# A change to a kernel

A Trainium2 kernel in raw Bass. Each change is traced through the code before it is run; then its result is given, and at the end why.

## The inputs

From the reference program:

~~~python
kernel_name = 'mk_hybrid_d1_jaxref_r8_5ee010'
~~~

The reference program's inputs, by name, type and shape:

~~~text
L0_attn_a_tokens: float32 [8, 256, 128]
L0_attn_a_Wq: float32 [128, 256]
L0_attn_a_Wkv: float32 [128, 1280]
L0_attn_a_Wout: float32 [1024, 128]
L0_attn_b_W: float32 [32, 128]
L0_attn_b_b: float32 [32]
L0_ffn_gate_w: float32 [32, 128]
L0_ffn_expert_gate: float32 [32, 64, 128]
L0_ffn_expert_up: float32 [32, 64, 128]
L0_ffn_expert_down: float32 [32, 128, 64]
L0_ffn_shared_gate_w: float32 [64, 128]
L0_ffn_shared_up_w: float32 [64, 128]
L0_ffn_shared_down_w: float32 [128, 64]
~~~

## The kernel

This version passes the check below. Parts that the changes do not touch are left out, as marked.

~~~python
from contextlib import ExitStack
import numpy as np
import concourse.bass as bass
from concourse import mybir
F32 = mybir.dt.float32
F32R = mybir.dt.float32r
I32 = mybir.dt.int32
ALU = mybir.AluOpType
ACT = mybir.ActivationFunctionType
AX = mybir.AxisListType
P = 128
B, L, D = 8, 256, 128
T = B * L
NT = T // P
H, DK, DV = 16, 16, 64
SLOT = 32
HG = P // SLOT
NG = H // HG
NS = B * NG
E, I, TOPK, NGRP, TOPG = 32, 64, 8, 8, 4
# ... lines 21 to 33 left out
QK = H * DK
WQ_G, WK_G, W_QK, W_V = 0, NG * P, 2 * NG * P, 2 * NG * P + 2 * QK
WA = W_V + H * DV
WG0, WU0, WD0, WS0 = 0, NE * P, 2 * NE * P, 3 * NE * P
WF = WS0 + P
WSD = WF
PIECES = 32
# ... lines 41 to 57 left out
def attention_turns(turns):
    order = [("xT", 0)]
    def coming(n, *names):
# ... lines 61 to 82 stand in the diff
def expert_turns(turns):
    for u in range(NU + 1):
        if u + 1 < NU:
            turns.add(MB, "px", u + 1)
            turns.add(MB, "pl", u + 1)
# ... lines 88 to 99 left out
    at, last = {}, {}
# ... lines 101 to 106 left out
def after(engine, semaphore, count):
    if count <= 0:
        return
    engine.wait_ge(semaphore, count)
def hybrid_layer(nc, x_in, wa_in, wo_in, wb_in, bb_in, gw_in, wf_in, sd_in, band, wdram, out):
# ... lines 112 to 115 left out
    with ExitStack() as ctx:
        def sb(name, shape, dt=F32):
            return ctx.enter_context(nc.sbuf_tensor(name, shape, dt))
# ... lines 119 to 130 left out
        wfh = sb("wfh", [P, WF + P], F32R)
        wfl = sb("wfl", [P, WF + P], F32R)
# ... lines 133 to 143 left out
        xnp = sb("xnp", [P, CT, P])
# ... lines 145 to 162 left out
        PS = ctx.enter_context(nc.psum_tensor("PS", [P, 8, 512], F32))
        Z = Sems(ctx, nc, "full0 full5 full6 full7 free0 free5 free6 free7")
        ld = Sems(ctx, nc, "in_x0 in_x in_wv in_wq in_wo in_wf0 in_wf1 in_sd in_gw in_wb in_bb zeroed")
        cs = Sems(ctx, nc, "id0 id half rid rbit low ind0 ind rm rf sel fpad zero sel1 sdz wah wal wfh wfl sdh sdl shz")
        A = Sems(ctx, nc, "stats mv ve rstd xn xTh vraw sqv n2v n2q nm rr vi vc vp qkh S relu a av Oc sqO "
                          "sr n th nmx rec f1 ff fhi f")
        F = Sems(ctx, nc, "p_stats p_mv p_ve p_nm p_rstd p_sh p_xn p_x32 p_xl p_th p_sc p_gs p_g8 p_gr p_gm p_gsel p_ms p_m8 p_mr "
                          "p_ws p_wsel p_winv p_comb wput bc0 bc1 bc2 bc3 G U silu t h hh hl dn oT")
        M = Sems(ctx, nc, "m_stats m_mv m_ve m_nm m_rstd m_sh m_xn m_mx m_ls m_e m_es m_er m_w m_put m_get m_bs2")
        fin_out = ctx.enter_context(nc.semaphore("out_written"))
        def full(*job):
            bank, k = turns.at[job]
            return Z(f"full{bank}"), k
        def freed(*job):
            bank, k = turns.at[job]
            return Z(f"free{bank}"), k
        def bank_of(*job):
            return turns.at[job][0]
        def free_of(*job):
            return Z(f"free{turns.at[job][0]}")
        with ExitStack() as att:
            def ab(name, shape, dt=F32):
# ... lines 185 to 193 stand in the diff
            qkh = ab("qkh", [P, NG, 2 * L], F32R)
            ql = ab("ql", [P, NG, L], F32R)
            kst = ab("kst", [P, NG, L], F32R)
            rl = ab("rl", [P, 2, 2, 2 * L])
            aT = ab("aT", [P, 2, HG, 2 * L])
            Osb = ab("Osb", [P, 2, NG, 2 * L])
            sqO = ab("sqO", [P, NG, 2 * L])
            OTs = ab("OTs", [P, NG, 2 * L])
            n2T = ab("n2T", [P, L])
            n2 = ab("n2", [P, 3, 2, 3 * H])
            nm = ab("nm", [P, 3, 2, 3 * H])
            rr = ab("rr", [P, 3, 2, 2 * H])
            vi = ab("vi", [P, 2, H])
            vc = ab("vc", [P, 2, H])
            n2o = ab("n2o", [P, 2, H])
            sr = ab("sr", [P, 2, H])
            nn = ab("nn", [P, 2, H])
            nmx = ab("nmx", [P, 2, H])
            rec = ab("rec", [P, 2, H])
            f1 = ab("f1", [P, 2, H])
# ... lines 214 to 224 stand in the diff
                return rest.enter_context(nc.sbuf_tensor(name, shape, dt))
            wbc0 = rb("wbc0", [P, NE, CH])
            sil = rb("sil", [P, 2, CH])
# ... lines 228 to 261 left out
            return X[:, tile * D:(tile + n) * D]
        def pair(u, p):
            return u * NP + p
# ... lines 265 to 272 stand in the diff
            sp.dma_start(wb[:, :], wb_in).then_inc(ld("in_wb"), 16)
            sp.dma_start(bb[:, :], bb_in.partition_broadcast(P)).then_inc(ld("in_bb"), 16)
            sp.dma_start(sdr[:, :], sd_in).then_inc(ld("in_sd"), 16)
            def weight_piece(k):
                after(sp, cs("wfl"), k - 1)
                sp.dma_start(wfs[:, k % 2, :], wf_in[:, k * PC:(k + 1) * PC]).then_inc(ld(f"in_wf{k % 2}"), 16)
            weight_piece(0)
            weight_piece(1)
            sp.wait_ge(cs("zero"), 1)
            for t in range(NT):
                sp.dma_start(band_rows[:, t, :], zero[:, :]).then_inc(ld("zeroed"), 16)
            for k in range(2, PIECES):
                weight_piece(k)
            def spread_weights(u):
                sp.wait_ge(*freed("pc", u))
                for k in range(4):
                    after(sp, F(f"bc{k}"), 32 * (u - 1))
                sp.dma_start(wdram[u % 2, :, :], wTs[:, :]).then_inc(F("wput"), 16)
# ... lines 291 to 301 stand in the diff
            def store(c):
                sp.wait_ge(*freed("fo", NC + c))
                sp.dma_start(out_tiles[:, c * CT:(c + 1) * CT, :],
# ... lines 305 to 312 left out
            sp.wait_ge(fin_out, 16 * NC)
        @block.gpsimd
        def _(pool):
# ... lines 316 to 348 left out
            def output_norms(q):
# ... lines 350 to 354 left out
                g.tensor_tensor(nn[:, :, :], sr[:, :, :], rr[:, q % 3, :, 0:H], ALU.mult).then_inc(A("n"), 1)
# ... lines 356 to 365 left out
            def prep_low(u):
                pool.wait_ge(*freed("px", u))
                g.tensor_tensor(fxl[u % 2][:, :], x32[:, :], fxh[u % 2][:, :].bitcast(F32), ALU.subtract).then_inc(F("p_xl"), 1)
# ... lines 369 to 372 left out
            for b in range(B):
                if b + 2 < B:
                    inverse_deviation(b + 2)
                if b:
                    output_norms(b - 1)
                if b + 1 < B:
# ... lines 379 to 386 stand in the diff
                after(pool, M("m_xn"), CT * c)
                g.tensor_scalar(mve[:, :], mmv[:, :, 1], LN_EPS, None, ALU.add).then_inc(M("m_ve"), 1)
                g.tensor_scalar(mnmean[:, :], mmv[:, :, 0], -1.0, None, ALU.mult).then_inc(M("m_nm"), 1)
# ... lines 390 to 394 left out
            def hidden_low(u, p):
                n = pair(u, p)
                pool.wait_ge(F("hh"), n + 1)
                if p < NE:
                    after(pool, F("dn"), n - RING + 1)
                    g.tensor_tensor(hl[:, n % RING, :], hb[:, n % RING, :], hh[:, n % RING, :].bitcast(F32),
                                    ALU.subtract).then_inc(F("hl"), 1)
                else:
                    after(pool, F("dn"), pair(u - 1, NE) + 1)
                    g.tensor_tensor(hls[0:I, :], hb[0:I, n % RING, :], hhs[0:I, :].bitcast(F32),
                                    ALU.subtract).then_inc(F("hl"), 1)
# ... lines 406 to 415 left out
                        mix_deviation(u - 1)
                    if p == 13 and u + 2 < NU:
                        prep_deviation(u + 2)
# ... lines 419 to 431 stand in the diff
                s.activation(v[:, n % 2, t, k * 512:(k + 1) * 512], PS[:, bank_of("v", n, t, k), :],
                             ACT.Copy).then_inc(free_of("v", n, t, k), 1)
            def square_values(n, t):
                act.wait_ge(*freed("v", n, t, 0))
                act.wait_ge(*freed("v", n, t, 1))
                after(act, A("n2v"), 2 * n + t)
# ... lines 438 to 445 stand in the diff
                s.activation(qkh[:, g, :], PS[:, bank_of("g", n, g), :], ACT.Copy).then_inc(A("qkh"), 1)
            def relu(i):
                if i >= NS:
                    return
                for f in range(2):
                    act.wait_ge(A("S"), 2 * i + f + 1)
                    after(act, A("a"), 2 * (i - 1) + f + 1)
                    s.activation(rl[:, f, :, :], PS[:, S0 + 2 * f:S0 + 2 * f + 2, :], ACT.Relu).then_inc(A("relu"), 1)
            def keep_output(i):
                b, g = divmod(i, NG)
                act.wait_ge(A("av"), i + 1)
                if b >= 2:
                    act.wait_ge(*freed("F", b - 2, g))
                s.activation(Osb[:, b % 2, g, :], PS[:, O0, :], ACT.Copy).then_inc(A("Oc"), 1)
                if b >= 1:
                    act.wait_ge(*full("nb", b - 1))
                s.activation(sqO[:, g, :], PS[:, O0, :], ACT.Square).then_inc(A("sqO"), 1)
            def keep_norms(q):
                act.wait_ge(*full("nb", q))
                if q:
                    act.wait_ge(*full("nt", q - 1))
                s.activation(n2T[:, :], PS[:, bank_of("nb", q), 0:L], ACT.Copy).then_inc(free_of("nb", q), 1)
            def keep_factors(q):
                act.wait_ge(*full("ft", q))
                if q:
                    act.wait_ge(*full("F", q - 1, NG - 1))
                s.activation(FT[:, :], PS[:, bank_of("ft", q), 0:L], ACT.Copy).then_inc(free_of("ft", q), 1)
            def tanh_norms(q):
                act.wait_ge(A("n"), q + 1)
                s.activation(th[:, :, :], nn[:, :, :], ACT.Tanh).then_inc(A("th"), 1)
            def weight_high(k):
                act.wait_ge(ld(f"in_wf{k % 2}"), 16 * (k // 2 + 1))
# ... lines 478 to 484 stand in the diff
            def prep_tokens(u):
                act.wait_ge(*full("px", u))
                after(act, F("p_xl"), u)
                if u:
                    act.wait_ge(*full("pl", u - 1))
                s.activation(x32[:, :], PS[:, bank_of("px", u), :], ACT.Copy).then_inc(F("p_x32"), 1)
                s.activation(fxh[u % 2][:, :], PS[:, bank_of("px", u), :], ACT.Copy).then_inc(free_of("px", u), 1)
            def prep_scores(u):
                act.wait_ge(*full("pl", u))
                s.activation(th0[:, :], PS[:, bank_of("pl", u), 0:CT * E], ACT.Tanh, scale=0.5).then_inc(free_of("pl", u), 1)
                act.wait_ge(*freed("pl", u))
                after(act, F("p_ms"), u)
                s.activation(sc[:, :], th0[:, :], ACT.Copy, bias=0.5, scale=0.5).then_inc(F("p_sc"), 1)
            def prep_weights(u):
                act.wait_ge(*full("pc", u))
# ... lines 500 to 521 stand in the diff
                keep_output(NG * b)
                if more:
                    keep_values(n, 0, 0)
# ... lines 525 to 527 left out
                weight_high(NG * b)
                relu(NG * b + 2)
                if more:
# ... lines 531 to 569 stand in the diff
                rows = P if p < NE else I
                after(act, F("h"), n - 1)
                s.activation(sil[0:rows, n % 2, :], PS[0:rows, G0 + n % 2, :], ACT.Silu).then_inc(F("silu"), 1)
            def hidden_high(u, p):
                n = pair(u, p)
                act.wait_ge(F("h"), n + 1)
                if p < NE:
                    after(act, F("dn"), n - RING + 1)
                    s.activation(hh[:, n % RING, :], hb[:, n % RING, :], ACT.Copy).then_inc(F("hh"), 1)
                else:
                    after(act, F("dn"), pair(u - 1, NE) + 1)
                    s.activation(hhs[0:I, :], hb[0:I, n % RING, :], ACT.Copy).then_inc(F("hh"), 1)
            def keep_sum(u):
                act.wait_ge(F("dn"), pair(u, NE) + 1)
                if u:
                    act.wait_ge(*full("fo", u - 1))
                s.activation(oT[:, :], PS[:, D0, :], ACT.Copy).then_inc(F("oT"), 1)
            def mix_normalise(c):
                act.wait_ge(M("m_sh"), c + 1)
                if c >= 2:
                    act.wait_ge(*full("mo", c - 2))
# ... lines 591 to 663 left out
        def _(dve):
            v_ = nc.vector
            dve.wait_ge(cs("rid"), 1)
            v_.tensor_scalar(rowbit[:, :], rowid[:, :], DK, None, ALU.bitwise_and).then_inc(cs("rbit"), 1)
            dve.wait_ge(cs("rbit"), 1)
            v_.tensor_scalar(lowrows[:, :], rowbit[:, :], -1.0 / DK, None, ALU.mult).then_inc(cs("low"), 1)
# ... lines 670 to 676 left out
            def token_stats(r):
                if r == 1:
                    dve.wait_ge(ld("in_x"), 16)
# ... lines 680 to 685 left out
            def normalise(r):
                dve.wait_ge(A("rstd"), r + 1)
                if r:
                    dve.wait_ge(*full("xT", r - 1))
                for t in range(2):
                    v_.tensor_scalar(xnA[:, t, :], Xt(2 * r + t), mvA[:, t, 0:1], rsA[:, t:t + 1],
# ... lines 692 to 698 stand in the diff
                v_.tensor_reduce(n2[:, n % 3, t, 2 * H:3 * H], sqv[:, :].rearrange("p (h d) -> p h d", d=DV),
# ... lines 700 to 706 stand in the diff
                dve.wait_ge(A("n2q"), 2 * n + t + 1)
                v_.tensor_scalar(nm[:, n % 3, t, :], n2[:, n % 3, t, :], NORM_EPS * NORM_EPS, None, ALU.max).then_inc(A("nm"), 1)
                dve.wait_ge(A("nm"), 2 * n + t + 1)
                v_.reciprocal(rr[:, n % 3, t, :], nm[:, n % 3, t, 0:2 * H]).then_inc(A("rr"), 1)
            def group_low(n, g):
                bank = bank_of("g", n, g)
                dve.wait_ge(A("qkh"), NG * n + g + 1)
                v_.tensor_tensor(ql[:, g, :], PS[:, bank, 0:L], qkh[:, g, 0:L].bitcast(F32), ALU.subtract)
                v_.scalar_tensor_tensor(kst[:, g, :], qkh[:, g, L:2 * L].bitcast(F32), lowrows[:, 0:1],
                                        PS[:, bank, L:2 * L], ALU.mult, ALU.add).then_inc(free_of("g", n, g), 1)
            def squares(i):
                if i >= NS:
                    return
                for f in range(2):
                    dve.wait_ge(A("relu"), 2 * i + f + 1)
                    after(dve, A("av"), i - 1)
                    v_.scalar_tensor_tensor(aT[:, i % 2, 2 * f:2 * f + 2, :], PS[:, S0 + 2 * f:S0 + 2 * f + 2, :], 0.0,
                                            rl[:, f, :, :], ALU.max, ALU.mult).then_inc(A("a"), 1)
            def gather_norms(q):
                dve.wait_ge(*full("nt", q))
                after(dve, A("sr"), q)
                n2i = PS[:, bank_of("nt", q), 0:2 * P].rearrange("p (i c x) -> p i c x", i=2, c=NG)
                v_.tensor_copy(n2o[:, :, :].rearrange("p i (c x) -> p i c x", c=NG), n2i[:, :, :, 0:HG]).then_inc(
                    free_of("nt", q), 1)
            def output_factors(q):
# ... lines 732 to 745 left out
                high, low = slots[:, :, :, 0:HG], slots[:, :, :, HG:2 * HG]
# ... lines 747 to 749 left out
            def scale_output(q, g):
                dve.wait_ge(*full("F", q, g))
                if q:
                    dve.wait_ge(*full("y", q - 1, 1))
                dve.wait_ge(A("Oc"), NG * q + g + 1)
                v_.tensor_tensor(OTs[:, g, :], Osb[:, q % 2, g, :], PS[:, bank_of("F", q, g), :],
                                 ALU.mult).then_inc(free_of("F", q, g), 1)
            def add_attention(q, it):
                dve.wait_ge(*full("y", q, it))
                v_.tensor_tensor(Xt(2 * q + it), Xt(2 * q + it), PS[:, bank_of("y", q, it), 0:P], ALU.add).then_inc(
                    free_of("y", q, it), 1)
            def weight_low(k):
                dve.wait_ge(cs("wfh"), k + 1)
                v_.tensor_tensor(wfl[:, k * PC:(k + 1) * PC], wfs[:, k % 2, :], wfh[:, k * PC:(k + 1) * PC].bitcast(F32),
                                 ALU.subtract).then_inc(cs("wfl"), 1)
            def prep_stats(u):
                if u < NC:
                    dve.wait_ge(*freed("y", 2 * u + 1, 1))
                else:
                    dve.wait_ge(*freed("mo", u - NC))
                for t in range(CT):
                    v_.bn_stats(stats[:, t, :], Xt((u % NC) * CT + t)).then_inc(F("p_stats"), 1)
                after(dve, F("p_sh"), u)
                dve.wait_ge(F("p_stats"), CT * (u + 1))
                for t in range(CT):
                    v_.bn_aggr(mv[:, t, :], stats[:, t, :]).then_inc(F("p_mv"), 1)
            def group_scores(u):
                dve.wait_ge(F("p_sc"), u + 1)
                v_.tensor_reduce(gs[:, :, 0:NGRP], sc[:, :].rearrange("p (t g e) -> p t g e", t=CT, e=EPG), AX.X,
                                 ALU.add).then_inc(F("p_gs"), 1)
                dve.wait_ge(F("p_gs"), u + 1)
                for t in range(CT):
                    v_.max(g8[:, t, :], gs[:, t, 0:NGRP]).then_inc(F("p_g8"), 1)
            def choose_groups(u):
                dve.wait_ge(F("p_g8"), CT * (u + 1))
                v_.tensor_copy(gr[:, :, 0:TOPG], g8[:, :, 0:TOPG]).then_inc(F("p_gr"), 1)
                dve.wait_ge(F("p_gr"), u + 1)
                for t in range(CT):
                    v_.match_replace(gm[:, t, :], gr[:, t, :], gs[:, t, :], -1.0).then_inc(F("p_gm"), 1)
            def mask_scores(u):
# ... lines 790 to 799 left out
            def choose_experts(u):
                dve.wait_ge(F("p_m8"), CT * (u + 1))
                for t in range(CT):
                    v_.match_replace(mr[:, t, :], m8[:, t, :], ms[:, t, :], 0.0).then_inc(F("p_mr"), 1)
                v_.tensor_reduce(ws[:, :], m8[:, :, :], AX.X, ALU.add).then_inc(F("p_ws"), 1)
            def combine(u):
                dve.wait_ge(F("p_mr"), CT * (u + 1))
                v_.tensor_tensor(wsel[:, :, :], ms[:, :, :], mr[:, :, :], ALU.subtract).then_inc(F("p_wsel"), 1)
# ... lines 808 to 811 left out
                if u:
                    dve.wait_ge(*full("pc", u - 1))
# ... lines 814 to 820 left out
            v_.memset(wfl[I:P, WSD:WSD + P].bitcast(F32), 0.0).then_inc(cs("sdz"), 1)
            dve.wait_ge(ld("in_x0"), 16)
# ... lines 823 to 902 stand in the diff
                if p < NE:
                    bank = up_bank[u, p][0]
# ... lines 905 to 908 left out
                    after(dve, F("hl"), n - RING + 1)
# ... lines 910 to 914 left out
            def add_experts(u):
                c = u % NC
                dve.wait_ge(*full("fo", u))
                v_.tensor_tensor(Xt(c * CT, CT), Xt(c * CT, CT), PS[:, bank_of("fo", u), :], ALU.add).then_inc(
                    free_of("fo", u), 1)
            def mix_stats(c):
                dve.wait_ge(*freed("fo", c))
# ... lines 922 to 927 left out
            def mix_logits(c):
# ... lines 929 to 935 left out
                v_.tensor_tensor(ls[:, :, :], lb[:, :, :], mx[:, :].unsqueeze(2).to_broadcast([P, CT, K]),
                                 ALU.subtract).then_inc(M("m_ls"), 1)
# ... lines 938 to 946 left out
            def mix_halo(c):
                dve.wait_ge(*full("mu", c))
                if c:
                    dve.wait_ge(*full("mo", c - 1))
                v_.tensor_copy(bs2[:, :, :], PS[0:K, bank_of("mu", c), 0:CT // 2 * P].rearrange("p (t l) -> p t l", l=P)).then_inc(
                    free_of("mu", c), 1)
            def add_mix(c):
                dve.wait_ge(*full("mo", c))
                v_.tensor_tensor(Xt(c * CT, CT), Xt(c * CT, CT), PS[:, bank_of("mo", c), :], ALU.add).then_inc(
                    free_of("mo", c), 1)
            for u in range(NU):
                first = u == 0
                for p in range(NP):
                    hidden(u, p)
                    if first:
                        if p == 0:
# ... lines 963 to 969 stand in the diff
                        if p == 8:
                            scale_output(B - 1, 0)
                            scale_output(B - 1, 1)
# ... lines 973 to 979 stand in the diff
                    if 2 <= u < NC + 2:
                        if p == 0:
# ... lines 982 to 1007 left out
        def _(pe):
            def mm(o, w, m, start, stop):
                return nc.tensor.matmul(o, w, m, start=start, stop=stop)
            def split3(o, wh_, wl_, mh_, ml_, start=True, stop=True):
                mm(o, wh_, mh_, start, False)
                mm(o, wh_, ml_, False, False)
                return mm(o, wl_, mh_, False, stop)
            filled = {MB: 0, W2: 0, W0: 0, W1: 0}
            def turn(*job):
# ... lines 1017 to 1019 left out
                after(pe, Z(f"free{bank}"), k - 1)
                return bank, Z(f"full{bank}")
            def transpose_tokens(n):
                pe.wait_ge(A("xn"), 2 * (n + 1))
                bank, done = turn("xT", n)
                for t in range(2):
                    last = nc.tensor.transpose(PS[:, bank, t * P:(t + 1) * P], xnA[:, t, :], ident[:, :])
# ... lines 1027 to 1033 stand in the diff
            def pairs(n, t):
                bank, done = turn("qk", n, t)
                by_token(n, t, W_QK, bank).then_inc(done, 1)
            def group(n, g):
                bank, done = turn("g", n, g)
# ... lines 1039 to 1045 stand in the diff
                    return
                b, g = divmod(i, NG)
                pe.wait_ge(*freed("g", b, g))
                after(pe, A("a"), 2 * i)
# ... lines 1050 to 1078 left out
            def transpose_norms(q):
                pe.wait_ge(*freed("nb", q))
                bank, done = turn("nt", q)
                for it in range(2):
                    last = nc.tensor.transpose(PS[:, bank, it * P:(it + 1) * P], n2T[:, it * P:(it + 1) * P], ident[:, :])
                last.then_inc(done, 1)
# ... lines 1085 to 1090 left out
            def spread_factors(q, g):
                pe.wait_ge(*freed("ft", q))
                bank, done = turn("F", q, g)
                rows = slice(SLOT * g, SLOT * (g + 1))
                for s in range(2):
                    last = mm(PS[:, bank, s * L:(s + 1) * L], sel[rows, s, :], FT[rows, :], True, True)
                last.then_inc(done, 1)
            def project(q, it):
                for g in range(NG):
                    pe.wait_ge(*freed("F", q, g))
                bank, done = turn("y", q, it)
                nk = H * DV // P
                for k in range(nk):
                    last = mm(PS[:, bank, 0:P], OTs[:, k // 2, (k % 2) * L + it * P:(k % 2) * L + (it + 1) * P], wout[:, k, :],
                              k == 0, k == nk - 1)
                last.then_inc(done, 1)
            def prep_transpose(u):
                pe.wait_ge(F("p_xn"), CT * (u + 1))
                bank, done = turn("px", u)
                for t in range(CT):
                    last = nc.tensor.transpose(PS[:, bank, t * P:(t + 1) * P], xnp[:, t, :], ident[:, :])
                last.then_inc(done, 1)
            def prep_logits(u):
                pe.wait_ge(F("p_x32"), u + 1)
                bank, done = turn("pl", u)
                for t in range(CT):
                    last = mm(PS[:, bank, t * E:(t + 1) * E], x32[:, t * P:(t + 1) * P], gw[:, :], True, True)
                last.then_inc(done, 1)
            def prep_combine(u):
                pe.wait_ge(F("p_comb"), u + 1)
                bank, done = turn("pc", u)
                for t in range(CT):
                    last = nc.tensor.transpose(PS[0:E, bank, t * P:(t + 1) * P], comb[:, t, :], ident[:, :])
# ... lines 1124 to 1140 stand in the diff
            pe.wait_ge(ld("in_gw"), 16)
            for b in range(B):
# ... lines 1143 to 1148 stand in the diff
                    pairs(n, 1)
                attend(NG * b)
                if more:
                    values(n, 0, 0)
                    values(n, 0, 1)
# ... lines 1154 to 1191 stand in the diff
                after(pe, F("silu"), n - 1)
                if n >= 2 and (n - 2) % NP == NE:
                    pe.wait_ge(F("h"), n - 1)
                if p == NE:
                    cols = slice(WS0, WS0 + P)
                    split3(PS[:, G0 + n % 2, :], wfh[:, cols], wfl[:, cols], xh_, xl_).then_inc(F("G"), 1)
                    return
                cols = slice(WG0 + p * P, WG0 + (p + 1) * P)
                split3(PS[:, G0 + n % 2, :], wfh[:, cols], wfl[:, cols], xh_, xl_).then_inc(F("G"), 1)
# ... lines 1201 to 1203 left out
                if u == 0 and p == 1:
                    pe.wait_ge(A("sqO"), NS)
                if bank == W0 and used is None:
                    pe.wait_ge(Z(f"free{W0}"), turns.count[W0])
                cols = slice(WU0 + p * P, WU0 + (p + 1) * P)
                split3(PS[:, bank, :], wfh[:, cols], wfl[:, cols], xh_, xl_).then_inc(F("U"), 1)
            def down(u, p):
# ... lines 1211 to 1216 left out
                if p < NE:
                    cols = slice(WD0 + p * P, WD0 + (p + 1) * P)
                    split3(PS[:, D0, :], wfh[:, cols], wfl[:, cols], hh[:, n % RING, :], hl[:, n % RING, :],
                           start=p == 0, stop=False).then_inc(F("dn"), 1)
                else:
                    cols = slice(WSD, WSD + P)
# ... lines 1223 to 1253 left out
            def mix_apply(c):
                pe.wait_ge(*freed("mb", c))
                pe.wait_ge(*freed("mu", c))
# ... lines 1257 to 1263 left out
            pe.wait_ge(A("a"), 2 * NS)
            pe.wait_ge(cs("wfl"), PIECES)
            pe.wait_ge(cs("sdl"), 1)
            pe.wait_ge(cs("sdz"), 2)
            pe.wait_ge(ld("in_wb"), 16)
            for u in range(NU):
                pe.wait_ge(F("p_xl"), u + 1)
                first = u == 0
                for p in range(NP):
# ... lines 1273 to 1276 left out
                        pe.wait_ge(cs("shz"), 2)
                    gate_up(u, p)
                    if p == LAG:
# ... lines 1280 to 1290 stand in the diff
                        if p == 8:
                            spread_factors(B - 1, 0)
                            spread_factors(B - 1, 1)
                        if p == 9:
                            spread_factors(B - 1, 2)
                            spread_factors(B - 1, 3)
# ... lines 1297 to 1322 left out
def layout(L0_attn_a_tokens, L0_attn_a_Wq, L0_attn_a_Wkv, L0_attn_a_Wout, L0_attn_b_W, L0_attn_b_b, L0_ffn_gate_w,
# ... lines 1324 to 1332 left out
    wa = np.concatenate([q_twice, k_twice, wq, wk.reshape(D, H * DK), wv.reshape(D, H * DV)], axis=1)
# ... lines 1334 to 1361 left out
~~~

## The check

Each version is built for the chip and then run in the instruction-level simulator with its race detector on. The run must end, and the outputs must be finite and agree with the reference within bounds. A version can fail by a data race, a semaphore race, a deadlock, NaN or inf, wrong values, a read of memory that it has not written, or a refusal by the build. The simulator fills memory that was never written with NaN and refuses most reads of bytes that still belong to an earlier tile.

## Change 1, to the kernel above

~~~diff
--- before.py
+++ after.py
@@ -61,22 +61,21 @@
         return list(names) if n < B else []
     def late(q, *names):
         return list(names) if q >= 0 else []
-    order += [("qk", 0, 0), ("qk", 0, 1), ("v", 0, 0, 0), ("v", 0, 0, 1), ("v", 0, 1, 0), ("v", 0, 1, 1)]
-    order += [("g", 0, g) for g in range(NG)] + [("xT", 1)]
+    order += [("g", 0, g) for g in range(NG)] + [("qk", 0, 0), ("qk", 0, 1)]
+    order += [("v", 0, 0, 0), ("v", 0, 0, 1), ("v", 0, 1, 0), ("v", 0, 1, 1), ("xT", 1)]
     for b in range(B):
         n, q, r = b + 1, b - 1, b - 2
-        last = b == B - 1
+        order += late(r, ("F", r, 2), ("F", r, 3)) + ([("pl", 0)] if b == B - 1 else [])
         order += coming(n, ("qk", n, 0), ("qk", n, 1), ("v", n, 0, 0), ("v", n, 0, 1)) + late(q, ("nb", q))
-        order += coming(n, ("v", n, 1, 0), ("v", n, 1, 1)) + late(q, ("nt", q)) + late(r, ("y", r, 0))
-        order += [("px", 0)] if last else []
-        order += coming(n, ("g", n, 0), ("g", n, 1), ("g", n, 2), ("g", n, 3)) + late(r, ("y", r, 1))
-        order += [("pl", 0)] if last else []
-        order += coming(n + 1, ("xT", n + 1)) + late(q, ("ft", q), ("F", q, 0), ("F", q, 1), ("F", q, 2), ("F", q, 3))
-        order += [("pc", 0)] if last else []
+        order += late(q, ("nt", q)) + coming(n, ("v", n, 1, 0), ("v", n, 1, 1)) + late(r, ("y", r, 0))
+        order += coming(n, ("g", n, 0), ("g", n, 1)) + ([("pc", 0)] if b == B - 1 else [])
+        order += coming(n, ("g", n, 2), ("g", n, 3)) + ([("px", 0)] if b == B - 2 else [])
+        order += coming(n + 1, ("xT", n + 1)) + late(q, ("ft", q)) + late(r, ("y", r, 1))
+        order += late(q, ("F", q, 0), ("F", q, 1))
     for k, job in enumerate(order):
         turns.add((W0, W1, W2)[k % 3], *job)
     r, q = B - 2, B - 1
-    order = [("y", r, 0), ("nb", q), ("nt", q), ("y", r, 1), ("ft", q)]
+    order = [("F", r, 2), ("F", r, 3), ("nb", q), ("y", r, 0), ("nt", q), ("y", r, 1), ("ft", q)]
     order += [("F", q, g) for g in range(NG)] + [("y", q, 0), ("y", q, 1)]
     for k, job in enumerate(order):
         turns.add((W0, W1)[k % 2], *job)
@@ -185,9 +184,9 @@
                 return att.enter_context(nc.sbuf_tensor(name, shape, dt))
             wah = ab("wah", [P, WA], F32R)
             wal = ab("wal", [P, WA], F32R)
-            xTh = ab("xTh", [P, 2, L], F32R)
-            xTl = ab("xTl", [P, 2, L], F32R)
-            sqqk = ab("sqqk", [P, 2 * QK])
+            xTh = ab("xTh", [P, L], F32R)
+            xTl = ab("xTl", [P, L], F32R)
+            sqqk = ab("sqqk", [P, 2, 2 * QK])
             sqv = ab("sqv", [P, H * DV])
             wfs = ab("wfs", [P, 2, PC])
             v = ab("v", [P, 2, 2, H * DV])
@@ -214,11 +213,11 @@
             th = ab("th", [P, 2, H])
             ff = ab("ff", [P, 2, H])
             FT = ab("FT", [P, L], F32R)
+            xnA = ab("xnA", [P, 2, P])
             stA = ab("stA", [P, 2, 6])
             mvA = ab("mvA", [P, 2, 2])
             veA = ab("veA", [P, 2])
             rsA = ab("rsA", [P, 2])
-        xnA = xnp[:, 0:2, :]
         wa = Osb[:, :, :, :].rearrange("p a g l -> p (a g l)")[:, 0:WA]
         with ExitStack() as rest:
             def rb(name, shape, dt=F32):
@@ -265,8 +264,8 @@
         @block.sync
         def _(sp):
             sp.dma_start(X[:, 0:2 * D].rearrange("p (t d) -> p t d", d=D), x_tiles[:, 0:2, :]).then_inc(ld("in_x0"), 16)
-            sp.dma_start(wa[:, W_V:WA], wa_in[:, W_V:WA]).then_inc(ld("in_wv"), 16)
-            sp.dma_start(wa[:, 0:W_V], wa_in[:, 0:W_V]).then_inc(ld("in_wq"), 16)
+            sp.dma_start(wa[:, 0:W_QK], wa_in[:, 0:W_QK]).then_inc(ld("in_wq"), 16)
+            sp.dma_start(wa[:, W_QK:WA], wa_in[:, W_QK:WA]).then_inc(ld("in_wv"), 16)
             sp.dma_start(X[:, 2 * D:NT * D].rearrange("p (t d) -> p t d", d=D), x_tiles[:, 2:NT, :]).then_inc(ld("in_x"), 16)
             sp.dma_start(wout[:, :, :], wo_in.rearrange("(k p) d -> p k d", p=P)).then_inc(ld("in_wo"), 16)
             sp.dma_start(gw[:, :], gw_in).then_inc(ld("in_gw"), 16)
@@ -291,11 +290,14 @@
                 sp.wait_ge(F("wput"), 16 * (u + 1))
                 after(sp, F("h"), pair(u - 1, 0))
                 if u == 0:
-                    sp.wait_ge(cs("wfl"), PIECES)
+                    sp.wait_ge(*full("g", B - 1, NG - 1))
+                    sp.wait_ge(A("n2v"), 2 * B)
                 if u == 1:
                     sp.wait_ge(*freed("y", B - 1, 1))
                 rows = wdram[u % 2, :, :].rearrange("(s m) t -> m s t", m=2)
                 for k in range(4):
+                    if u == 0 and k == 3:
+                        sp.wait_ge(cs("wfl"), PIECES)
                     for m in range(2):
                         sp.dma_start(wbc[u % 2][m * I:(m + 1) * I, 4 * k:4 * k + 4, :],
                                      rows[m, 4 * k:4 * k + 4, :].partition_broadcast(I)).then_inc(F(f"bc{k}"), 16)
@@ -379,8 +381,9 @@
                     for t in range(2):
                         value_scales(b + 1, t)
                         scale_values(b + 1, t)
-                else:
+                if b == B - 3:
                     prep_deviation(0)
+                if b == B - 2:
                     prep_low(0)
             def mix_deviation(c):
                 pool.wait_ge(M("m_mv"), CT * (c + 1))
@@ -419,13 +422,15 @@
         @block.scalar
         def _(act):
             s = nc.scalar
-            act.wait_ge(ld("in_wv"), 16)
-            s.activation(wah[:, W_V:WA], wa[:, W_V:WA], ACT.Copy).then_inc(cs("wah"), 1)
+            act.wait_ge(ld("in_wq"), 16)
+            s.activation(wah[:, 0:W_QK], wa[:, 0:W_QK], ACT.Copy).then_inc(cs("wah"), 1)
             def tokens_high(n):
                 act.wait_ge(*full("xT", n))
-                if n >= 2:
-                    act.wait_ge(*full("g", n - 2, NG - 1))
-                s.activation(xTh[:, n % 2, :], PS[:, bank_of("xT", n), 0:L], ACT.Copy).then_inc(A("xTh"), 1)
+                if n:
+                    act.wait_ge(*full("g", n - 1, NG - 1))
+                if n == 1:
+                    act.wait_ge(*full("v", 0, 1, 1))
+                s.activation(xTh[:, :], PS[:, bank_of("xT", n), 0:L], ACT.Copy).then_inc(A("xTh"), 1)
             def keep_values(n, t, k):
                 act.wait_ge(*full("v", n, t, k))
                 after(act, A("av"), NG * (n - 1))
@@ -438,8 +443,8 @@
                 s.activation(sqv[:, :], v[:, n % 2, t, :], ACT.Square).then_inc(A("sqv"), 1)
             def square_pairs(n, t):
                 act.wait_ge(*full("qk", n, t))
-                after(act, A("n2q"), 2 * n + t)
-                s.activation(sqqk[:, :], PS[:, bank_of("qk", n, t), :], ACT.Square).then_inc(free_of("qk", n, t), 1)
+                after(act, A("n2q"), 2 * (n - 1) + t + 1)
+                s.activation(sqqk[:, t, :], PS[:, bank_of("qk", n, t), :], ACT.Square).then_inc(free_of("qk", n, t), 1)
             def group_high(n, g):
                 act.wait_ge(*full("g", n, g))
                 after(act, A("S"), 2 * (NG * (n - 1) + g + 1))
@@ -478,7 +483,8 @@
                 s.activation(wfh[:, k * PC:(k + 1) * PC], wfs[:, k % 2, :], ACT.Copy).then_inc(cs("wfh"), 1)
             def prep_normalise(u):
                 act.wait_ge(F("p_sh"), u + 1)
-                act.wait_ge(*(full("px", u - 1) if u else full("xT", B - 1)))
+                if u:
+                    act.wait_ge(*full("px", u - 1))
                 for t in range(CT):
                     s.activation(xnp[:, t, :], Xt((u % NC) * CT + t), ACT.Identity, bias=shift[:, t:t + 1],
                                  scale=rstd[:, t:t + 1]).then_inc(F("p_xn"), 1)
@@ -500,22 +506,26 @@
                 after(act, F("wput"), 16 * u)
                 s.activation(wTs[:, :], PS[0:E, bank_of("pc", u), :], ACT.Copy).then_inc(free_of("pc", u), 1)
             tokens_high(0)
-            act.wait_ge(ld("in_wq"), 16)
-            s.activation(wah[:, 0:W_V], wa[:, 0:W_V], ACT.Copy).then_inc(cs("wah"), 1)
+            group_high(0, 0)
+            group_high(0, 1)
+            act.wait_ge(ld("in_wv"), 16)
+            s.activation(wah[:, W_QK:WA], wa[:, W_QK:WA], ACT.Copy).then_inc(cs("wah"), 1)
+            group_high(0, 2)
+            group_high(0, 3)
+            relu(0)
             square_pairs(0, 0)
             square_pairs(0, 1)
             for t in range(2):
                 keep_values(0, t, 0)
                 keep_values(0, t, 1)
                 square_values(0, t)
-            for g in range(NG):
-                group_high(0, g)
             tokens_high(1)
-            relu(0)
             for b in range(B):
                 n, q = b + 1, b - 1
                 more, last = n < B, b == B - 1
                 relu(NG * b + 1)
+                if last:
+                    prep_scores(0)
                 if more:
                     square_pairs(n, 0)
                     square_pairs(n, 1)
@@ -531,39 +541,37 @@
                     square_values(n, 0)
                     keep_values(n, 1, 0)
                     keep_values(n, 1, 1)
-                if last:
-                    prep_normalise(0)
                 keep_output(NG * b + 1)
                 if more:
                     square_values(n, 1)
                 weight_high(NG * b + 1)
+                if b == B - 2:
+                    prep_normalise(0)
+                relu(NG * b + 3)
+                if more:
+                    group_high(n, 0)
+                    group_high(n, 1)
                 if last:
-                    prep_tokens(0)
-                relu(NG * b + 3)
+                    prep_weights(0)
+                keep_output(NG * b + 2)
+                if more:
+                    group_high(n, 2)
+                    group_high(n, 3)
                 if b:
                     tanh_norms(q)
-                if more:
-                    group_high(n, 0)
-                    group_high(n, 1)
-                keep_output(NG * b + 2)
-                if more:
-                    group_high(n, 2)
-                    group_high(n, 3)
                 weight_high(NG * b + 2)
-                if last:
-                    prep_scores(0)
                 relu(NG * b + 4)
                 if n + 1 < B:
                     tokens_high(n + 1)
+                keep_output(NG * b + 3)
                 if b:
                     keep_factors(q)
-                keep_output(NG * b + 3)
                 weight_high(NG * b + 3)
                 if b == 0:
                     act.wait_ge(ld("in_sd"), 16)
                     s.activation(wfh[0:I, WSD:WSD + P], sdr[:, :], ACT.Copy).then_inc(cs("sdh"), 1)
-                if last:
-                    prep_weights(0)
+                if b == B - 2:
+                    prep_tokens(0)
             def gate(u, p):
                 n = pair(u, p)
                 act.wait_ge(F("G"), n + 1)
@@ -692,7 +700,7 @@
                                      ALU.subtract, ALU.mult).then_inc(A("xn"), 1)
             def tokens_low(n):
                 dve.wait_ge(A("xTh"), n + 1)
-                v_.tensor_tensor(xTl[:, n % 2, :], PS[:, bank_of("xT", n), 0:L], xTh[:, n % 2, :].bitcast(F32),
+                v_.tensor_tensor(xTl[:, :], PS[:, bank_of("xT", n), 0:L], xTh[:, :].bitcast(F32),
                                  ALU.subtract).then_inc(free_of("xT", n), 1)
             def value_norms(n, t):
                 dve.wait_ge(A("sqv"), 2 * n + t + 1)
@@ -700,7 +708,7 @@
                                  AX.X, ALU.add).then_inc(A("n2v"), 1)
             def pair_norms(n, t):
                 dve.wait_ge(*freed("qk", n, t))
-                v_.tensor_reduce(n2[:, n % 3, t, 0:2 * H], sqqk[:, :].rearrange("p (h d) -> p h d", d=DK),
+                v_.tensor_reduce(n2[:, n % 3, t, 0:2 * H], sqqk[:, t, :].rearrange("p (h d) -> p h d", d=DK),
                                  AX.X, ALU.add).then_inc(A("n2q"), 1)
             def clear_norms(n, t):
                 dve.wait_ge(A("n2v"), 2 * n + t + 1)
@@ -823,80 +831,86 @@
             token_stats(0)
             normalise(0)
             dve.wait_ge(cs("wah"), 1)
-            v_.tensor_tensor(wal[:, W_V:WA], wa[:, W_V:WA], wah[:, W_V:WA].bitcast(F32), ALU.subtract).then_inc(cs("wal"), 1)
+            v_.tensor_tensor(wal[:, 0:W_QK], wa[:, 0:W_QK], wah[:, 0:W_QK].bitcast(F32), ALU.subtract).then_inc(cs("wal"), 1)
             tokens_low(0)
+            dve.wait_ge(cs("low"), 1)
+            group_low(0, 0)
+            group_low(0, 1)
             dve.wait_ge(cs("wah"), 2)
-            v_.tensor_tensor(wal[:, 0:W_V], wa[:, 0:W_V], wah[:, 0:W_V].bitcast(F32), ALU.subtract).then_inc(cs("wal"), 1)
-            dve.wait_ge(cs("low"), 1)
+            v_.tensor_tensor(wal[:, W_QK:WA], wa[:, W_QK:WA], wah[:, W_QK:WA].bitcast(F32), ALU.subtract).then_inc(cs("wal"), 1)
+            group_low(0, 2)
+            group_low(0, 3)
             token_stats(1)
+            squares(0)
+            normalise(1)
             pair_norms(0, 0)
             pair_norms(0, 1)
             for t in range(2):
                 value_norms(0, t)
                 clear_norms(0, t)
-            normalise(1)
-            for g in range(NG):
-                group_low(0, g)
             tokens_low(1)
-            squares(0)
             dve.wait_ge(cs("sel1"), 2)
             dve.wait_ge(cs("fpad"), 1)
             for b in range(B):
                 n, q, r = b + 1, b - 1, b - 2
                 more, last = n < B, b == B - 1
+                if r >= 0:
+                    scale_output(r, 2)
+                    scale_output(r, 3)
                 if n + 1 < B:
                     token_stats(n + 1)
-                if last:
-                    prep_stats(0)
+                if b:
+                    weight_low(NG * b - 1)
                 squares(NG * b + 1)
                 if more:
                     pair_norms(n, 0)
                     pair_norms(n, 1)
-                weight_low(NG * b)
                 if n + 1 < B:
                     normalise(n + 1)
+                if last:
+                    group_scores(0)
+                    choose_groups(0)
+                if b:
+                    gather_norms(q)
+                weight_low(NG * b)
+                squares(NG * b + 2)
                 if more:
                     value_norms(n, 0)
                     clear_norms(n, 0)
-                squares(NG * b + 2)
-                if b:
-                    gather_norms(q)
-                weight_low(NG * b + 1)
+                if b == B - 3:
+                    prep_stats(0)
+                if last:
+                    mask_scores(0)
+                    choose_experts(0)
+                    combine(0)
                 if more:
                     value_norms(n, 1)
                     clear_norms(n, 1)
+                weight_low(NG * b + 1)
                 squares(NG * b + 3)
                 if r >= 0:
                     add_attention(r, 0)
                 if more:
                     group_low(n, 0)
                     group_low(n, 1)
-                weight_low(NG * b + 2)
+                    group_low(n, 2)
+                    group_low(n, 3)
                 if b:
                     output_factors(q)
-                if more:
-                    group_low(n, 2)
-                    group_low(n, 3)
-                if last:
-                    group_scores(0)
-                    choose_groups(0)
-                    mask_scores(0)
+                weight_low(NG * b + 2)
                 squares(NG * b + 4)
-                if r >= 0:
-                    add_attention(r, 1)
                 if n + 1 < B:
                     tokens_low(n + 1)
-                if last:
-                    choose_experts(0)
-                    combine(0)
-                weight_low(NG * b + 3)
                 if b == 0:
                     dve.wait_ge(cs("sdh"), 1)
                     v_.tensor_tensor(wfl[0:I, WSD:WSD + P], sdr[:, :], wfh[0:I, WSD:WSD + P].bitcast(F32),
                                      ALU.subtract).then_inc(cs("sdl"), 1)
+                if r >= 0:
+                    add_attention(r, 1)
                 if b:
-                    for g in range(NG):
-                        scale_output(q, g)
+                    scale_output(q, 0)
+                    scale_output(q, 1)
+            weight_low(NS - 1)
             def hidden(u, p):
                 n = pair(u, p)
                 dve.wait_ge(F("silu"), n + 1)
@@ -963,7 +977,7 @@
                             v_.memset(hhs[I:P, :].bitcast(F32), 0.0).then_inc(cs("shz"), 1)
                             v_.memset(hls[I:P, :].bitcast(F32), 0.0).then_inc(cs("shz"), 1)
                             prep_stats(1)
-                        if p == 1:
+                        if p == 2:
                             gather_norms(B - 1)
                         if p == 5:
                             output_factors(B - 1)
@@ -973,7 +987,10 @@
                         if p == 9:
                             scale_output(B - 1, 2)
                             scale_output(B - 1, 3)
-                        if p in (0, 2):
+                        if p == 0:
+                            scale_output(B - 2, 2)
+                            scale_output(B - 2, 3)
+                        if p in (1, 3):
                             add_attention(B - 2, p // 2)
                         if p in (10, 11):
                             add_attention(B - 1, p - 10)
@@ -1027,7 +1044,7 @@
                 last.then_inc(done, 1)
             def by_token(n, t, w0, bank):
                 cols = slice(t * P, (t + 1) * P)
-                return split3(PS[:, bank, :], xTh[:, n % 2, cols], xTl[:, n % 2, cols], wah[:, w0:w0 + 512], wal[:, w0:w0 + 512])
+                return split3(PS[:, bank, :], xTh[:, cols], xTl[:, cols], wah[:, w0:w0 + 512], wal[:, w0:w0 + 512])
             def values(n, t, k):
                 bank, done = turn("v", n, t, k)
                 by_token(n, t, W_V + 512 * k, bank).then_inc(done, 1)
@@ -1039,7 +1056,7 @@
                 for part, w0 in enumerate((WQ_G, WK_G)):
                     cols = slice(w0 + g * P, w0 + (g + 1) * P)
                     last = split3(PS[:, bank, part * L:(part + 1) * L], wah[:, cols], wal[:, cols],
-                                  xTh[:, n % 2, :], xTl[:, n % 2, :])
+                                  xTh[:, :], xTl[:, :])
                 last.then_inc(done, 1)
             def score(i):
                 if i >= NS:
@@ -1124,17 +1141,18 @@
                 last.then_inc(done, 1)
             pe.wait_ge(cs("id"), 1)
             transpose_tokens(0)
+            pe.wait_ge(cs("wal"), 1)
+            pe.wait_ge(*freed("xT", 0))
+            for g in range(NG):
+                group(0, g)
+            score(0)
             pe.wait_ge(cs("wal"), 2)
-            pe.wait_ge(*freed("xT", 0))
             pairs(0, 0)
             pairs(0, 1)
             for t in range(2):
                 values(0, t, 0)
                 values(0, t, 1)
-            for g in range(NG):
-                group(0, g)
             transpose_tokens(1)
-            score(0)
             pe.wait_ge(cs("ind"), 4)
             pe.wait_ge(cs("sel"), 4)
             pe.wait_ge(ld("in_wo"), 16)
@@ -1143,6 +1161,11 @@
                 n, q, r = b + 1, b - 1, b - 2
                 more, last_batch = n < B, b == B - 1
                 score(NG * b + 1)
+                if r >= 0:
+                    spread_factors(r, 2)
+                    spread_factors(r, 3)
+                if last_batch:
+                    prep_logits(0)
                 if more:
                     pe.wait_ge(*freed("xT", n))
                     pairs(n, 0)
@@ -1154,38 +1177,37 @@
                 if b:
                     norms(q)
                 score(NG * b + 2)
+                if b:
+                    transpose_norms(q)
                 if more:
                     values(n, 1, 0)
                     values(n, 1, 1)
                 attend(NG * b + 1)
-                if b:
-                    transpose_norms(q)
                 if r >= 0:
                     project(r, 0)
-                if last_batch:
-                    prep_transpose(0)
                 score(NG * b + 3)
                 if more:
                     group(n, 0)
                     group(n, 1)
+                if last_batch:
+                    prep_combine(0)
                 attend(NG * b + 2)
                 if more:
                     group(n, 2)
                     group(n, 3)
-                if r >= 0:
-                    project(r, 1)
-                if last_batch:
-                    prep_logits(0)
+                if b == B - 2:
+                    prep_transpose(0)
                 score(NG * b + 4)
                 if n + 1 < B:
                     transpose_tokens(n + 1)
                 attend(NG * b + 3)
                 if b:
                     transpose_factors(q)
-                    for g in range(NG):
-                        spread_factors(q, g)
-                if last_batch:
-                    prep_combine(0)
+                if r >= 0:
+                    project(r, 1)
+                if b:
+                    spread_factors(q, 0)
+                    spread_factors(q, 1)
             def gate_up(u, p):
                 n = pair(u, p)
                 xh_, xl_ = fxh[u % 2][:, :], fxl[u % 2][:, :]
@@ -1280,11 +1302,14 @@
                         down(u, 0)
                     if first:
                         if p == 0:
-                            project(B - 2, 0)
+                            spread_factors(B - 2, 2)
+                            spread_factors(B - 2, 3)
                             norms(B - 1)
                         if p == 1:
+                            project(B - 2, 0)
+                        if p == 2:
                             transpose_norms(B - 1)
-                        if p == 2:
+                        if p == 3:
                             project(B - 2, 1)
                         if p == 6:
                             transpose_factors(B - 1)
~~~

### Trace

1. Hunks in order.
 - `attention_turns`: the job order over W0, W1, W2, and the two-bank tail, which gains F(r,2), F(r,3).
 - Buffers: xTh, xTl drop to one slot; sqqk goes to two; xnA becomes its own buffer instead of a view of xnp.
 - sync: the weight halves split at W_QK; `spread_weights(0)` starts earlier, with `wfl` awaited only at k == 3.
 - pool: prep_deviation(0) at b=5, prep_low(0) at b=6.
 - ACT: wah halves, the xTh guard, the sqqk slot and its n2q wait, prep_normalise without its xT wait, a new order.
 - DVE: the same slots, a new order, weight_low shifted by one, scale_output split two and two.
 - DVE expert tail: gather at p=2, scale_output(6,2/3) at p=0, add_attention at p=1 and 3.
 - PE: the matching order, groups first at start-up, spread_factors split, tail moved.

2. Does PE issue turns in the listed order? Start: xT0, g0..g3, qk, qk, four v, xT1; PE runs transpose_tokens(0), four groups, score(0), pairs, values, transpose_tokens(1). Middle b=3: F(1,2), F(1,3), qk, qk, v, v, nb, nt, v, v, y0, four g, xT5, ft, y1, F(2,0), F(2,1); PE matches. b=6 adds px after g3; b=7 gives F, F, pl, nb, nt, y0, pc, ft, y1, F, F. Both match. Tail: F, F, nb, y0, nt, y1, ft, then four F and two y; PE p=0,1,2,3,6 agrees.

3. Can bank reuse deadlock at start? xT0 is in W0, g0 in W1, g1 in W2, g2 in W0, g3 in W1. g3 needs group_low(0,0), which DVE issues before `dve.wait_ge(cs("wah"), 2)`. ACT reaches its second wah copy after group_high(0,1), so this moves. qk0 needs g1, qk1 g2, v00 g3. DVE's normalise(1) now stands before pair_norms(0): it needs the pool's inverse deviation of 1. The pool's opening lines are left out; in the printed loop inverse_deviation(b+2) precedes the value scales of b+1, the same order as the new DVE sequence.

4. Middle trip, numbering b=3 jobs 0..19. Job 3 (qk1) needs F(1,2), freed by scale_output at the start of DVE's trip. Job 7 (nt) needs v00, copied by ACT after keep_output(12), whose attend PE has already issued. Job 10 (y0) needs gather_norms. Job 13 (g2) needs add_attention(1,0), after squares(15); relu(15) precedes group_high on ACT, and score(15) precedes group on PE. Job 14 (g3) needs group_low(4,0). Job 18 (F0) needs tokens_low(5), after squares(16), while ACT issues relu(16) before tokens_high(5). Job 19 needs keep_factors, whose ft is already issued. No cycle.

5. Last trips. At b=6 px is freed by prep_tokens(0) at ACT's end; F(5,0) needs it, and ACT needs ft and attend(27) before it, both earlier on PE. At b=7 y(5,0) needs pl, freed by prep_scores after relu(29). pc needs nb; prep_combine waits p_comb, which DVE produces after squares(30), before squares(31). ACT's prep_weights follows relu(31), whose score(31) PE issues before prep_combine. F(6,0) needs pc freed. These close.

6. Is xTh overwritten too early? `act.wait_ge(*full("g", n - 1, NG - 1))` covers pairs and values for n≥2, since PE issues them before the groups and the Trainium skill says matmuls complete in program order. For n=1 the values come later, hence the added `full("v", 0, 1, 1)`. xTl is written after A("xTh") reaches n+1, inheriting both. Closed.

7. sqqk: slot t at n waits n2q ≥ 2(n-1)+t+1, exactly the count after pair_norms(n-1,t); n=0 waits nothing. Split weights: groups use columns 0..1023 = W_QK, guarded by wal 1; pairs and values use 1024..2559, guarded by wal 2.

8. Does the early wbc0 DMA hit live attention data? The rest stack reuses the att region. With NE taken as 16 and CH as 512, wbc0 covers 32768 bytes, 8192 per k. Att offsets: wah 0, wal 10240, xTh 20480, xTl 21504, sqqk 22528, sqv 26624, wfs 30720, v about 32288. The old three changed buffers total 2048·3 and the new 1024+1024+4096, so later offsets hold until xnA. k=0..2 reach byte 24575: wah, wal, xTh, xTl, sqqk slot 0. Full g(7,3) covers the PE reads; n2v 16 follows pair_norms(7,0) on DVE. k=3 covers sqqk slot 1, sqv, wfs and the start of v slot 0, batch 6. Its wfl wait of 32 follows scale_output(6,1), after F(6,1), after all attends. Closed.

9. Weight pieces: DVE does 0,1,2, then 3..6, up to 27..30, then 31: 32 increments. Piece 29 needs wfl 28, from weight_low(27) at the start of b=7; ACT needs it only at weight_high(29). No stall.

10. Split F: project(r,0) waits all four frees; F(r,2), F(r,3) come at the same trip's start. FT is rewritten by keep_factors(q) only after full F(q-1,3). OTs is protected by full y(q-1,1). Osb slot reuse at g=2 waits freed F(b-2,2), issued at the start of trip b.

11. xnp has no xT reader now, so the dropped wait guarded only the old view. prep_stats(0) at b=5 waits freed y(1,1), from b=3. xnA adds 1024 bytes; the total cannot be formed.

12. Tail: F(6,2) in W0 and F(6,3) in W1 have freed predecessors. nb waits scale_output(6,2), DVE p=0 after hidden(0,0), fed by gate_up(0,0). Gather at p=2 follows nt at PE p=2; output_factors is at p=5. The ACT and pool calls between them, and the rest aliases over Osb, are left out. Jobs number 150, so W2 ends with F(6,1), freed before wfl reaches 32; PE awaits that before gate_up.

13. The riskiest new access is the early wbc0 load over attention buffers; full g(7,3), n2v 16 and the k == 3 wait close it. The remaining risk lies in left-out tail lines. The forecast is a pass.

Verdict before the run: it passes the check (chance of passing: 77 in 100).

### Result

The version passed the check. It also gave the right result on a Trainium2 chip.

## Why change 1 passed

A near version failed with a data race:

~~~text
RaceCondition: Single-core race (core 0)
WRITE(wbc0) without proper synchronization with prior op READ(wfs) which is DVE instruction #412, but this WRITE is only synchronized with DVE instructions through #402. The current op is SDMA packets on HWDGE queue of SP (qSPDynamicHW) engines 0,1,2,3,4,5,6,7,8,9,10,11,12,13,14,15 (#64 on engine 0).
Prior Instruction I-3761 : DVE TensorTensor wait:S[wfh]>=31 out=[dt.float32r@wfl_set+5880:[[6400, 128], [1, 196]]] in=[dt.float32@wfs_set:[[392, 128], [1, 196]], dt.float32@wfh_set+5880:[[6400, 128], [1, 196]]] op=AluOpType.subtract  update:S[wfl]++1
[cut]
~~~

From that version to this one:

~~~diff
--- before.py
+++ after.py
@@ -297,4 +297,6 @@
                 rows = wdram[u % 2, :, :].rearrange("(s m) t -> m s t", m=2)
                 for k in range(4):
+                    if u == 0 and k == 3:
+                        sp.wait_ge(cs("wfl"), PIECES)
                     for m in range(2):
                         sp.dma_start(wbc[u % 2][m * I:(m + 1) * I, 4 * k:4 * k + 4, :],
~~~

The place that could most easily have broken is the first load of `wbc0`. `rb("wbc0", [P, NE, CH])` reuses bytes of the closed attention buffers, and the change lets the load start before the attention work ends. The kernel before the change held all of it behind `sp.wait_ge(cs("wfl"), PIECES)`.

With 8192 bytes per `k`, pieces 0 to 2 end at byte 24576: `wah`, `wal`, `xTh`, `xTl` and `sqqk` slot 0. The waits `full("g", B - 1, NG - 1)` and `A("n2v")` at 16 retire their readers. Piece 3 covers `sqqk` slot 1, `sqv`, `wfs` (bytes 30720 to 32288) and the first 480 bytes of `v`.

The near version lacked only the `k == 3` wait. Its message pairs WRITE(wbc0) with DVE #412, the read of `wfs` whose output starts at 5880 = 30 · 196, so `weight_low(30)`. SP's own last `weight_piece` wait, `k - 1` for k = 31, reaches only `wfl` 30, which ends with `weight_low(29)`.

With `PIECES` = 32 awaited at k = 3, `weight_low(30)` and `weight_low(31)` are done. The latter also follows `scale_output(6, 1)`, hence every attend that reads `v`.

The deciding rule, from code and message: a DMA write over a reused buffer must be ordered after the last compute instruction on each engine that reads it.

The trace in hindsight. Step 8 decided it: it laid the attention buffers under the four pieces of `wbc0` and put `wfs` under k = 3, behind the `wfl` wait of 32. Step 8 took `NE` as 16 and `CH` as 512 without printed definitions; the message's pitches of 392 for `wfs` and 6400 for `wfl` agree with `PC` = 196 and `NE` = 16. Step 3 leaned on the pool's left-out opening lines, step 11 could not form the space total, and step 12 left out the ACT and pool calls of the tail. The pass settles those doubts for the simulator; the right result on the chip is reported separately.

To carry over. When a DMA into memory reused from closed buffers is moved earlier and split, map each piece in bytes onto the old buffers, and check that the wait before that piece covers the last reader of every buffer under it.
